# A change to a kernel

A Trainium2 kernel in raw Bass. Each change is traced through the code before it is run; then its result is given, and at the end why.

## The inputs

From the reference program:

~~~python
kernel_name = 'mk_prb_d1_jaxref_r4_306c30'
_drawn_inputs = setup_inputs
def setup_inputs(seed: int=0):
    np.random.seed(seed)
    _w = jnp.asarray
    def _L0_attn_setup():
        import jax, jax.numpy as jnp
        import numpy as np
        import math
        NH, NKV, D = (32, 8, 128)
        def _alibi_slopes(n):
            cp2 = 2 ** math.floor(math.log2(n))
            base = 2.0 ** (-8.0 / cp2)
            slopes = base ** np.arange(1, cp2 + 1, dtype=np.float32)
            if cp2 != n:
                extra_base = 2.0 ** (-4.0 / cp2)
                extra = extra_base ** np.arange(1, 1 + 2 * (n - cp2), 2, dtype=np.float32)
                slopes = np.concatenate([slopes, extra])
            return slopes.astype(np.float32)
        key = jax.random.key(seed)
        k1, k2, k3 = jax.random.split(key, 3)
        B, S, H = (4, 256, 1024)
        qkv_out = NH * D + 2 * NKV * D
        return {'hidden_states': jax.random.normal(k1, (B, S, H), jnp.float32) * 0.02, 'w_qkv': jax.random.normal(k2, (H, qkv_out), jnp.float32) * 0.02, 'w_o': jax.random.normal(k3, (NH * D, H), jnp.float32) * 0.02}
    _L0_attn_in = _L0_attn_setup()
    def _L0_ffn_setup():
        import jax, jax.numpy as jnp
        import numpy as np
        RANKS = (8, 16, 32, 64)
        TOPK = 1
        SCALING = 1.0 / 4
        key = jax.random.key(seed)
        ks = jax.random.split(key, 7)
        D_IN, D_OUT, MAX_R, N_RANKS = (1024, 1024, 64, len(RANKS))
        B_, S_ = (4, 512)
        return {'hidden_states': jax.random.normal(ks[0], (B_, S_, D_IN), jnp.float32), 'W': jax.random.normal(ks[1], (D_OUT, D_IN), jnp.float32) * 0.02, 'b': jax.random.normal(ks[2], (D_OUT,), jnp.float32) * 0.02, 'A': jax.random.normal(ks[3], (MAX_R, D_IN), jnp.float32) * 0.02, 'B': jnp.zeros((D_OUT, MAX_R), jnp.float32) + jax.random.normal(ks[4], (D_OUT, MAX_R), jnp.float32) * 0.02, 'gate_w': jax.random.normal(ks[5], (N_RANKS, D_IN), jnp.float32) * 0.02, 'gate_b': jax.random.normal(ks[6], (N_RANKS,), jnp.float32) * 0.02}
    _L0_ffn_in = _L0_ffn_setup()
    _d = {'L0_attn_hidden_states': _L0_attn_in['hidden_states'], 'L0_attn_w_qkv': _L0_attn_in['w_qkv'], 'L0_attn_w_o': _L0_attn_in['w_o'], 'L0_ffn_W': _L0_ffn_in['W'], 'L0_ffn_b': _L0_ffn_in['b'], 'L0_ffn_A': _L0_ffn_in['A'], 'L0_ffn_B': _L0_ffn_in['B'], 'L0_ffn_gate_w': _L0_ffn_in['gate_w'], 'L0_ffn_gate_b': _L0_ffn_in['gate_b']}
    _x0 = _d['L0_attn_hidden_states']
    _d['L0_attn_hidden_states'] = jax.random.normal(jax.random.fold_in(jax.random.key(seed), 1), (4, 512, 1024), dtype=_x0.dtype)
    del _x0
    return _d
def setup_inputs(seed=0):
    import zlib
    import numpy as np
    out = dict(_drawn_inputs(seed))
    spreads = {}
    factors = {'L0_ffn_b': 3.562, 'L0_ffn_gate_b': 25.518}
    for name, (base, spread) in spreads.items():
        noise = np.random.default_rng([zlib.crc32(name.encode()), seed]).standard_normal(out[name].shape)
        drawn = base * np.exp(spread * noise) if base else spread * noise
        out[name] = jnp.asarray(drawn.astype(out[name].dtype))
    for name, factor in factors.items():
        out[name] = (out[name] * factor).astype(out[name].dtype)
    return out
~~~

## The kernel

This version passes the check below. Parts that the changes do not touch are left out, as marked.

~~~python
from contextlib import ExitStack
import numpy as np
import concourse.bass as bass
from concourse import mybir
ALU = mybir.AluOpType
ACT = mybir.ActivationFunctionType
AX = mybir.AxisListType
F32 = mybir.dt.float32
F32R = mybir.dt.float32r
P = 128
HIDDEN = 1024
HEADS = 32
KV_HEADS = 8
G = HEADS // KV_HEADS
D = 128
BATCH = 4
SEQ = 512
TOKENS = BATCH * SEQ
SCALE = float(D) ** -0.5
EPS = 1e-5
RANKS = (8, 16, 32, 64)
R = max(RANKS)
E = len(RANKS)
MASKED = 1e36
AG = R + E
LK = R + 1
PAIRS = BATCH // 2
TT = 8
KT = 4
QT = SEQ // P
NP = QT * (QT + 1) // 2 * P
OFF = [P * (i * (i + 1) // 2) for i in range(QT)]
TOFF = {0: 0, 1: 512, 3: 896, 2: 1024}
MATRICES = 7
VALUES, KEYS, FFN, Q0, Q1, Q2, Q3 = range(MATRICES)
QUERIES = {Q0: 0, Q1: 1, Q2: 2, Q3: 3}
STEPS = 7
STARTS = (0, 1, 3)
LAST = Q3
TOTAL = PAIRS * MATRICES * STEPS
UNITS = BATCH * HEADS
EARLY = 6
SETS = UNITS // G
PARTS = 2 * STEPS
SHARES = (range(0, 4), range(4, 7), range(7, 11), range(11, 14))
OUT_SUMS = ((0, 3), (0, 2), (0, 6), (0, 4), (1, 3), (1, 2), (1, 6), (1, 4))
SUM_SHARES = (range(0, 3), range(3, 4), range(4, 7), range(7, 8))
GROUPS = KV_HEADS
GROUP_UNITS = SETS // GROUPS * G
CHUNK = 128
CHUNKS = 8 * KV_HEADS
STEP_CHUNKS = (0, 1, 1, 2, 2, 1, 1)
LAST_CHUNKS = (1, 1, 1, 2, 2, 1, 0)
WO_ORDER = (0, 1, 6, 4, 3, 5, 2)
WO_HALVES = (slice(0, 3), slice(3, 7))
WO_PLACES = 11
ACC_PLACES = 3
def block_program(nc, x, w_all, w_o, w_ag, w_lora, gate_b, consts, out):
    with ExitStack() as ctx:
        base = 16512
        def at(name, offset, shape, dt=F32):
            return nc.alloc_sbuf_tensor_at(name, shape, dt, offset=base + offset)
        def sem(name):
            return ctx.enter_context(nc.semaphore(name))
        K = 1024
        x_hi = at("x_hi", 0, [P, STEPS, KT, SEQ], F32R)
        x_lo = at("x_lo", 56 * K, [P, STEPS, KT, SEQ], F32R)
        x_raw = at("x_raw", 56 * K, [P, STEPS, KT, SEQ])
        w_hi = at("w_hi", 112 * K, [P, 3, 1024], F32R)
        w_lo = at("w_lo", 124 * K, [P, 3, 1024], F32R)
        raw = [at(f"raw{i}", (136 + 8 * i) * K, [P, KT * 512]) for i in range(4)]
        res_a = at("res_a", 168 * K, [P, 4, 512])
        res_b = at("res_b", 176 * K, [P, 4, 512])
        res_hi = at("res_hi", 184 * K, [P, 4, 512], F32R)
        lora_hi = at("lora_hi", 184 * K, [P, HIDDEN], F32R)
        lora_lo = at("lora_lo", 188 * K, [P, HIDDEN], F32R)
        lora_raw = at("lora_raw", 176 * K, [P, HIDDEN])
        rows = at("rows", 16 * K, [P, TT, HIDDEN])
        ag_raw = at("ag_raw", 192 * K, [P, 8 * AG])
        ag_hi = at("ag_hi", 192 * K + 2176, [P, 8 * AG], F32R)
        ag_lo = at("ag_lo", 192 * K + 4352, [P, 8 * AG], F32R)
        ag_rows = at("ag_rows", 192 * K + 6528, [P, 1024])
        ag_out = at("ag_out", 192 * K + 10624, [P, TT, AG])
        u_mask = at("u_mask", 192 * K, [P, TT, R])
        u_hi = at("u_hi", 192 * K + 2176, [P, 1024], F32R)
        u_lo = at("u_lo", 192 * K + 6528, [P, 1024], F32R)
        d_hi = at("d_hi", 192 * K, [P, 512], F32R)
        d_lo = at("d_lo", 192 * K + 10624, [P, 512], F32R)
        wp_raw = [at(f"wp_raw{i}", (192 + 2 * i) * K, [P, 4, CHUNK]) for i in range(2)]
        wp = [at("wp_blocks", 196 * K, [P, 3, 2, CHUNK], F32R), at("wp_sums", 199 * K, [P, 4, 2, CHUNK], F32R)]
        rest = 192 * K + 12800
        ident = at("ident", rest, [P, P])
        stats = at("stats", rest + 512, [P, 2, 2, 6])
        moments = at("moments", rest + 640, [P, TT, 2])
        rstd = at("rstd", rest + 704, [P, TT])
        root = at("root", rest + 736, [P, TT])
        newton = at("newton", rest + 768, [P, TT])
        shift = at("shift", rest + 800, [P, TT])
        gbias = at("gbias", rest + 832, [P, E])
        gate_buf = at("gate_buf", rest + 864, [P, 2, TT, E])
        gate_col = at("gate_col", rest + 1120, [P, 10, TT])
        slopes = at("slopes", rest + 1440, [P, HEADS])
        neg_max = at("neg_max", rest + 1568, [P, QT])
        row_sum = at("row_sum", rest + 1600, [P, QT])
        row_inv = at("row_inv", rest + 1632, [P, QT])
        d_mask = at("d_mask", rest + 1664, [P, QT, R])
        q = at("q", 0, [P, 2, 2, SEQ], F32R)
        k = at("k", 8 * K, [P, 2, 2, SEQ], F32R)
        v = at("v", 16 * K, [P, 2, 2, SEQ], F32R)
# ... lines 110 to 114 left out
        pt_lo = at("pt_lo", 76 * K, [P, 2, NP], F32R)
        wo = [at(f"wo{i}", place_ * K, [P, 8, 2, CHUNK], F32R) for i, place_ in enumerate((*range(86, 158, 8), 34, 42))]
        op_hi = at("op_hi", 158 * K, [P, STEPS, 2, P], F32R)
        places = [i * K for i in (177, 178, 179, 54, 55, 32, 33)]
        op_lo = [at(f"op_lo{i}", place_, [P, 2, P], F32R) for i, place_ in enumerate(places)]
        op_raw = [at(f"op_raw{i}", place_, [P, 2, P]) for i, place_ in enumerate(places)]
        op_raw[6] = at("op_last", rest + 1664, [P, 2, P])
        acc = at("acc", 180 * K, [P, ACC_PLACES, 2, HIDDEN])
        qk_s = nc.dram_tensor("qk_s", (BATCH, HEADS + KV_HEADS, P, 2, SEQ), F32).ap()
        v_s = nc.dram_tensor("v_s", (BATCH, KV_HEADS, P, 2, QT, D), F32).ap()
        acc_s = nc.dram_tensor("acc_s", (TOKENS, HIDDEN), F32).ap()
        lora_s = nc.dram_tensor("lora_s", (2, LK, HIDDEN), F32).ap()
        wo_s = nc.dram_tensor("wo_s", (KV_HEADS, STEPS, P, 8, 2, CHUNK), F32).ap()
        banks = [ctx.enter_context(nc.psum_tensor(f"ps{i}", [P, 512], F32)) for i in range(8)]
# ... lines 129 to 132 left out
        SCORES = (3, 2, 1, 0)
# ... lines 134 to 173 left out
        s_lora_s = sem("s_lora_s")
        s_lora_in = sem("s_lora_in")
        s_ag_raw = sem("s_ag_raw")
        s_ag_hi = sem("s_ag_hi")
        s_ag_lo = sem("s_ag_lo")
        s_ag = sem("s_ag")
        s_ag_row = sem("s_ag_row")
        s_agt = sem("s_agt")
        s_ag_out = sem("s_ag_out")
        s_gate = sem("s_gate")
        s_gate_exp = sem("s_gate_exp")
        s_u = sem("s_u")
        s_ut = sem("s_ut")
        s_u_hi = sem("s_u_hi")
        s_u_lo = sem("s_u_lo")
        s_q = [sem(f"s_q{i}") for i in range(2)]
        s_k = [sem(f"s_k{i}") for i in range(2)]
        s_v = [sem(f"s_v{i}") for i in range(2)]
        s_wp_raw = [sem(f"s_wp_raw{i}") for i in range(2)]
        s_wp_sum = sem("s_wp_sum")
        s_wp_hi = sem("s_wp_hi")
        s_wp_lo = sem("s_wp_lo")
        s_wp_out = [sem(f"s_wp_out{i}") for i in range(2)]
        s_wo = [sem(f"s_wo{i}") for i in range(STEPS)]
        s_bias = sem("s_bias")
        s_scores = sem("s_scores")
        s_rest = sem("s_rest")
        s_neg_max = sem("s_neg_max")
        s_exp = sem("s_exp")
        s_inv = sem("s_inv")
        s_probs = sem("s_probs")
        s_pt = sem("s_pt")
        s_pt_hi = sem("s_pt_hi")
        s_pt_lo = sem("s_pt_lo")
        s_o = sem("s_o")
        s_at_raw = sem("s_at_raw")
        s_op_sum = sem("s_op_sum")
# ... lines 211 to 216 left out
        def number(pr, m, st):
            return (pr * MATRICES + m) * STEPS + st
        def place(n):
            return n // (MATRICES * STEPS), n // STEPS % MATRICES, n % STEPS
        def bank_of(n, s):
            return banks[4 * (n % 2) + s]
        def by_act(n):
            _, m, st = place(n)
            return m != FFN and st in (0, 2, 3)
        def drained(n, s):
            before = sum(by_act(i) == by_act(n) for i in range(n))
            return (s_drain_a if by_act(n) else s_drain_v), 4 * before + s + 1
        def split(n, half):
            return 2 * n + half + 1
        def sums(pr, m):
            return 4 * (pr * MATRICES + m)
        def plain(pr, m):
            return pr * (MATRICES - 1) + m - (m > FFN)
        def stored_h(pr, m, i):
            return 16 * (4 * plain(pr, m) + i)
        def stored(pr, m, i):
            return 16 * (2 * (pr * MATRICES + m) + i)
        def stores_h(pr, m, i):
            return stored_h(pr, m, i) + 16 * 3 * (4 * pr + (min(i, 4) if m == VALUES else 4))
        def stores_r(pr, m, i):
            return stored(pr, m, i) + 16 * 3 * (2 * pr + (min(i, 2) if m == VALUES else 2))
        WEIGHT = (0, 1, 0, 3, 2, 1, 3)
        SUM = {2: 3, 3: 1, 4: 2, 5: 4}
        def loaded(pr, m, st):
            g = pr * MATRICES + m
            return 16 * ((2 * g + 2) if st == 6 else (2 * g + 1) if WEIGHT[st] == 3 else g + 1)
        def turned(pr, t):
            return [bank_of(number(pr, VALUES, 0 if t == 0 else 1), c) for c in range(4)]
        def in_tiles(bank):
            return bank[:, :].rearrange("p (k c) -> p k c", k=KT)
        def unit(n):
            return n // (2 * G) % PAIRS, n // GROUP_UNITS, n // G % 2, n % G
        def fills(n):
            s, c = (n - 2) // G - 1, (n - 2) % G
            if s < 0 or s >= SETS:
                return []
            return [(s, part // STEPS, part % STEPS) for part in SHARES[c]]
        def shaped(n):
            s, c = (n - 1) // G - 1, (n - 1) % G
            if not 0 <= s < SETS:
                return s, [], []
            return s, [OUT_SUMS[i] for i in SUM_SHARES[c]], list(SHARES[c])
        def at_blocks(s, tile):
            one, two = at_raw[s % 2]
            first, second = slice(tile * P, (tile + 1) * P), slice((tile + 2) * P, (tile + 3) * P)
            return one[:, :, first], two[:, :, first], one[:, :, second], two[:, :, second]
        def op_source(s, part):
            tile, k = part // STEPS, part % STEPS
            b11, b21, _, b22 = at_blocks(s, tile)
            return {0: b11, 1: b21, 5: b22}.get(k, op_raw[k][:, :, :])
        def op_used(s, part):
            return PARTS * s + part - STEPS + 1
        def jobs(pr, m, st, part):
            if m not in QUERIES:
                return []
            counts = STEP_CHUNKS * QUERIES[m] + (LAST_CHUNKS if m == LAST else STEP_CHUNKS)[:st + 1]
            c = pr * CHUNKS // PAIRS + sum(counts[:-1])
            if counts[-1] == 1:
                return [(c, part)]
            return [(c + part, half) for half in range(2)] if counts[-1] else []
        def wo_place(group, step):
            return (STEPS * group + step) % WO_PLACES
        def used(group, step):
            turn_ = STEPS * group + step - WO_PLACES
            if turn_ < 0:
                return None
            last = SETS // GROUPS * (turn_ // STEPS + 1) - 1
            return PARTS * last + STEPS + turn_ % STEPS + 1
        block = ctx.enter_context(nc.Block())
        @block.sync
        def _(sp):
            sp.dma_start(ident[:, :], consts[:, SEQ:SEQ + P]).then_inc(s_ident, 16)
            def tokens(pr, t):
                if pr:
                    sp.wait_ge(s_bank, 4 * (number(pr - 1, LAST, t + 2) + 1))
                for j in range(2):
                    sp.dma_start(rows[:, 2 * t + j, :],
                                 x[bass.ds((pr * 2 + j) * SEQ + t * P, P), :]).then_inc(s_rows[2 * t + j], 16)
            def weights(pr, m, i, st):
                if st is not None:
                    sp.wait_ge(s_w_lo, split(number(pr, m, 0) + st, 1))
                sp.dma_start(raw[i][:, :], w_all[m, i]).then_inc(s_raw[i], 16)
            def chunk(c):
                sp.dma_start(wp_raw[c % 2][:, :, :], w_o[c]).then_inc(s_wp_raw[c % 2], 16)
            def operands_out(pr, m, st, part):
                if (m, st, part) == (Q0, 0, 0):
                    sp.wait_ge(s_bank, 4 * (number(pr, FFN, STEPS - 1) + 1))
                    chunk(pr * CHUNKS // PAIRS)
                    chunk(pr * CHUNKS // PAIRS + 1)
                for c, half in jobs(pr, m, st, part):
                    sp.wait_ge(s_wp_lo, 2 * c + half + 1)
                    sp.dma_start(wo_s[c // 8, WO_HALVES[half], :, c % 8].rearrange("k p l c -> p k l c"),
                                 wp[half][:, :, :, :].bitcast(F32)).then_inc(s_wp_out[half], 16)
                    if half and c % (CHUNKS // PAIRS) + 2 < CHUNKS // PAIRS:
                        chunk(c + 2)
            def operands_are_out(count):
                for half in range(2):
                    sp.wait_ge(s_wp_out[half], 16 * count)
            tokens(0, 0)
            tokens(0, 1)
            weights(0, 0, 0, None)
            tokens(0, 2)
            tokens(0, 3)
            for i in range(1, 4):
                weights(0, 0, i, None)
            for pr in range(PAIRS):
                for m in range(MATRICES):
                    if m == VALUES:
                        sp.wait_ge(s_xt, 2 * TT * (pr + 1))
                        operands_are_out(CHUNKS // PAIRS * pr)
                        sp.dma_start(ag_raw[:, :], w_ag).then_inc(s_ag_raw, 16)
                    follow = None if pr == PAIRS - 1 and m == MATRICES - 1 else (m + 1) % MATRICES
                    operands_out(pr, m, 0, 0)
                    operands_out(pr, m, 0, 1)
# ... lines 336 to 343 left out
                    sp.dma_start(raw[3][:, :], w_all[m, 3]).then_inc(s_raw[3], 16)
                    if m == LAST and follow is not None:
                        tokens(pr + 1, 0)
                    operands_out(pr, m, 2, 1)
                    operands_out(pr, m, 3, 0)
                    if follow is not None:
                        sp.wait_ge(s_w_lo, split(number(pr, m, 4), 1))
                        sp.dma_start(raw[2][:, :], w_all[follow, 2]).then_inc(s_raw[2], 16)
                        if m == LAST:
                            tokens(pr + 1, 1)
                    operands_out(pr, m, 3, 1)
                    operands_out(pr, m, 4, 0)
                    if follow is not None:
                        sp.wait_ge(s_w_lo, split(number(pr, m, 5), 1))
                        sp.dma_start(raw[1][:, :], w_all[follow, 1]).then_inc(s_raw[1], 16)
                        if m == LAST:
                            tokens(pr + 1, 2)
                    operands_out(pr, m, 4, 1)
                    operands_out(pr, m, 5, 0)
                    if follow is not None:
                        sp.wait_ge(s_w_lo, split(number(pr, m, 6), 1))
                        sp.dma_start(raw[3][:, :], w_all[follow, 3]).then_inc(s_raw[3], 16)
                        if m == LAST:
                            tokens(pr + 1, 3)
                    operands_out(pr, m, 5, 1)
                    operands_out(pr, m, 6, 0)
                    operands_out(pr, m, 6, 1)
            def out_operand(group, step):
                if used(group, step) is not None:
                    sp.wait_ge(s_fill, used(group, step))
                sp.dma_start(wo[wo_place(group, step)][:, :, :, :].bitcast(F32), wo_s[group, WO_ORDER.index(step)]).then_inc(s_wo[step], 16)
            def out_weights(n):
                if n == 1:
                    sp.wait_ge(s_bank, 4 * TOTAL)
                    operands_are_out(CHUNKS)
                if n in range(1, STEPS + 1):
                    out_operand(0, n - 1)
                group, since = n // GROUP_UNITS, n % GROUP_UNITS
                if since == 6 and group:
                    for step in range(4, STEPS):
                        out_operand(group, step)
                if since in range(10, 14) and group + 1 < GROUPS:
                    out_operand(group + 1, since - 10)
            def sums_home(pr, b, t):
                return bass.ds((pr * TT + b * QT + t) * P, P)
            def take_in(p):
                (pr, _, b, _), tile = unit(p // 2 * G), p % 2
                if p >= ACC_PLACES:
                    sp.wait_ge(s_out[p % ACC_PLACES], 32 * (p // ACC_PLACES))
                for half in range(2):
                    sp.dma_start(acc[:, p % ACC_PLACES, half, :], acc_s[sums_home(pr, b, tile + 2 * half), :]
                                 ).then_inc(s_acc_in[p % ACC_PLACES], 16)
            def put_out(p):
                (pr, g, b, _), tile = unit(p // 2 * G), p % 2
                sp.wait_ge(s_acc, STEPS * (p + 1))
                for half in range(2):
                    to = out if g == GROUPS - 1 else acc_s
                    sp.dma_start(to[sums_home(pr, b, tile + 2 * half), :], acc[:, p % ACC_PLACES, half, :]
                                 ).then_inc(s_out[p % ACC_PLACES], 16)
            def sums_in_and_out(n):
                if n == 3:
                    sp.wait_ge(s_store_h, stores_h(2, VALUES, 0))
                    sp.wait_ge(s_store_a, stores_r(2, VALUES, 0))
                    sp.wait_ge(s_store_b, stores_r(2, VALUES, 0))
                if n in range(3, 3 + ACC_PLACES):
                    take_in(n - 3)
                p, due = (n - 10) // 2, (n - 10) % 2 == 0
                if due and 0 <= p < 2 * SETS:
                    put_out(p)
                if not due and 0 <= p < 2 * SETS - ACC_PLACES:
                    take_in(p + ACC_PLACES)
            sp.wait_ge(s_bank, 4 * (number(PAIRS - 1, LAST, 2) + 1))
            for n in range(UNITS):
                pr, g, b, h = unit(n)
# ... lines 418 to 432 left out
                if n == 0:
                    sp.wait_ge(s_bank, 4 * (number(PAIRS - 1, LAST, 4) + 1))
                    sp.dma_start(dist[:, :], consts[:, 0:SEQ]).then_inc(s_dist, 16)
                out_weights(n)
# ... lines 437 to 442 left out
        def _(pool):
# ... lines 444 to 460 left out
            def store(m, pr, i, j, level, source, signal):
                b = pr * 2 + j
                if m == VALUES:
                    for t in range(QT):
                        pool.dma_start(v_s[b, 4 * i:4 * i + 4, :, level, t, :].rearrange("g p d -> p g d"),
                                       source[:, t, :].rearrange("p (g d) -> p g d", g=4)).then_inc(signal, 16)
                    return
                first = (HEADS if m == KEYS else 8 * QUERIES[m]) + 4 * i
                pool.dma_start(qk_s[b, first:first + 4, :, level, :].rearrange("h p c -> p h c"),
                               source).then_inc(signal, 16)
            def block_of(dram, pr, i, j):
                b = pr * 2 + j
                return dram[bass.ds(b * SEQ, SEQ), i * 512:(i + 1) * 512].rearrange("(t p) c -> p t c", p=P)
# ... lines 474 to 519 left out
            def out_sum(s, tile, k):
                b11, b21, b12, b22 = at_blocks(s, tile)
                to = op_raw[k][:, :, :]
                first, second = {3: (b12, b11), 2: (b22, op_raw[3][:, :, :]), 4: (b22, b12),
                                 6: (b21, op_raw[2][:, :, :])}[k]
                if k == 6 and (s or tile):
                    pool.wait_ge(s_op_lo, op_used(s, tile * STEPS + k))
                elif s or tile:
                    pool.wait_ge(s_fill, op_used(s, tile * STEPS + k))
                if k in (2, 6):
                    pool.wait_ge(s_op_sum, len(OUT_SUMS) * s + OUT_SUMS.index((tile, {2: 3, 6: 2}[k])) + 1)
                nc.gpsimd.tensor_tensor(to, first, second, ALU.subtract).then_inc(s_op_sum, 1)
            def out_low(s, part):
                if s or part >= STEPS:
                    pool.wait_ge(s_fill, op_used(s, part))
                pool.wait_ge(s_op_hi, PARTS * s + part + 1)
                nc.gpsimd.tensor_tensor(op_lo[part % STEPS][:, :, :], op_source(s, part),
                                        op_hi[:, part % STEPS].bitcast(F32), ALU.subtract).then_inc(s_op_lo, 1)
            for n in range(UNITS + G + 2):
                s, new_sums, new = shaped(n)
# ... lines 540 to 548 left out
        def _(pe):
            def product(to, st, mv, start, stop):
                (st_hi, st_lo), (mv_hi, mv_lo) = st, mv
                pe.matmul(to, st_hi, mv_hi, start=start, stop=False, skip_group_check=True)
                pe.matmul(to, st_hi, mv_lo, start=False, stop=False, skip_group_check=True)
                return pe.matmul(to, st_lo, mv_hi, start=False, stop=stop, skip_group_check=True)
            def operand(n, kt, s):
                _, m, st = place(n)
                slot, at_ = (2 * n + kt // 2) % 3, 512 * (kt % 2)
                if m in (VALUES, FFN):
                    mine, whole = slice(s * P, (s + 1) * P), slice(at_, at_ + 512)
                    return ((x_hi[:, st, kt, mine], x_lo[:, st, kt, mine]),
                            (w_hi[:, slot, whole], w_lo[:, slot, whole]))
                mine = slice(at_ + s * P, at_ + (s + 1) * P)
                return ((w_hi[:, slot, mine], w_lo[:, slot, mine]),
                        (x_hi[:, st, kt, :], x_lo[:, st, kt, :]))
            def free(n, s):
                if n >= 2:
                    pe.wait_ge(*drained(n - 2, s))
            def weights_ready(n, half):
                pe.wait_ge(s_w_lo, split(n, half))
            def lora(to, s, half, operands):
                mine, cols = slice(s * P, (s + 1) * P), slice(half * 512, (half + 1) * 512)
                u_h, u_l = operands
                return product(to[:, :], (u_h[0:LK, mine], u_l[0:LK, mine]),
                               (lora_hi[0:LK, cols], lora_lo[0:LK, cols]), False, True)
            first_batch, second_batch = [(u_hi[:, j * SEQ:(j + 1) * SEQ], u_lo[:, j * SEQ:(j + 1) * SEQ]) for j in range(2)]
            LORA = {1: (0, first_batch), 4: (1, second_batch), 5: (0, second_batch), 6: (1, (d_hi, d_lo))}
# ... lines 577 to 635 left out
            def first_step(pr):
                turn(pr, 1)
                first_tile(pr, 0)
                turn(pr, 2)
                first_tile(pr, 1)
                turn(pr, 3)
                first_tile(pr, 2)
                first_tile(pr, 3)
# ... lines 644 to 686 left out
            def after_between(pr, m, st):
                if m == KEYS and st == 0:
                    pe.wait_ge(s_ag_row, 2 * pr + 2)
                if m == KEYS and st == 3:
                    pe.wait_ge(s_ag_out, 2 * (pr + 1))
                if m == KEYS + 1 and st == 0:
                    pe.wait_ge(s_u_lo, 3 * (pr + 1))
            def scores(n):
# ... lines 695 to 698 left out
                for c, i in enumerate((3, 2, 0, 1)):
                    if n and i != 1:
                        pe.wait_ge(s_neg_max, QT * (n - 1) + (c + 1 if i else 4))
                    cut, keys = slice(i * P, (i + 1) * P), slice(0, (i + 1) * P)
                    if i == 0:
# ... lines 704 to 712 left out
            def transposes(n):
                pe.wait_ge(s_probs, n + 1)
                if n:
                    pe.wait_ge(s_pt_lo, 3 * n)
                for (to, _, _), blocks in zip(t_banks, (
                        [(0, i) for i in range(4)], [(1, 1), (1, 2), (1, 3), (3, 3)], [(2, 2), (2, 3)])):
                    if to is ps_t1 and n >= 2:
                        pe.wait_ge(s_at_raw, n // 2)
                    for c, (j, i) in enumerate(blocks):
                        last = pe.transpose(to[:, c * P:(c + 1) * P],
                                            probs[:, n % 2, OFF[i] + j * P:OFF[i] + (j + 1) * P], ident[:, :])
                    last.then_inc(s_pt, 1)
            def attend(n):
# ... lines 726 to 729 left out
                if first >= 2:
                    pe.wait_ge(s_at_raw, first // 2)
                for half, js in enumerate(((0, 1), (0, 1, 3, 2))):
                    for j in js:
# ... lines 734 to 780 left out
        def _(act):
            def high(to, source, signal):
                nc.scalar.activation(to, source, ACT.Copy).then_inc(signal, 1)
            def weights(n, half):
# ... lines 785 to 799 left out
            def deviation(pr, t):
                act.wait_ge(s_var, pr * QT + t + 1)
                two = slice(2 * t, 2 * t + 2)
                nc.scalar.activation(root[:, two], root[:, two], ACT.Sqrt).then_inc(s_std, 1)
            def normalised(pr, t):
                act.wait_ge(s_rstd, pr * QT + t + 1)
                for j in range(2):
                    tile = rows[:, 2 * t + j, :]
                    nc.scalar.activation(tile, tile, ACT.Identity, bias=shift[:, 2 * t + j:2 * t + j + 1],
                                         scale=rstd[:, 2 * t + j:2 * t + j + 1]).then_inc(s_xn, 1)
            def turned_tile(pr, t):
                i, mine = pr * QT + t, slice(t * P, (t + 1) * P)
                b11, b21, b12, b22 = (in_tiles(bank) for bank in turned(pr, t))
                act.wait_ge(s_xt, 4 * i + 1)
                high(x_hi[:, 0, :, mine], b11, s_x0_hi)
                for c, (slot, source) in enumerate(((4, b12), (5, b22), (1, b21))):
                    act.wait_ge(s_xt, 4 * i + (3, 4, 2)[c])
                    high(x_raw[:, slot, :, mine], source, s_x_raw)
            def second_tile(pr, t):
                i, mine = pr * QT + t, slice(t * P, (t + 1) * P)
                act.wait_ge(s_x_raw, 3 * i + 3)
                high(x_hi[:, 1, :, mine], x_raw[:, 1, :, mine], s_x1_hi)
            def operands(pr):
                for t in range(1, QT):
                    turned_tile(pr, t)
                    second_tile(pr, t - 1)
                    if t + 2 < QT:
                        deviation(pr, t + 2)
                        normalised(pr, t + 2)
                second_tile(pr, QT - 1)
            def later_operand(pr, m, st, half):
                if m != VALUES or st not in range(1, STEPS - 1):
                    return
                act.wait_ge(s_t, 3 * QT * (pr + 1))
                high(x_hi[:, st + 1, 2 * half:2 * half + 2, :], x_raw[:, st + 1, 2 * half:2 * half + 2, :], s_x_hi)
            def leave(n):
# ... lines 836 to 838 left out
                if st in (0, 2, 3):
# ... lines 840 to 842 left out
                    else:
                        act.wait_ge(s_store_a, stores_r(pr, m, 0 if st == 0 else 1))
                    for s in range(4):
                        act.wait_ge(s_bank, 4 * n + s + 1)
# ... lines 847 to 863 left out
            def gate_parts(pr, m, st):
                if m == VALUES and st == 0 and pr == 0:
                    act.wait_ge(s_lora_raw, 16)
                    high(lora_hi[0:LK, :], lora_raw[0:LK, :], s_lora_hi)
                if m == VALUES and st == 3:
                    act.wait_ge(s_ag_raw, 16 * (pr + 1))
                    high(ag_hi[:, :], ag_raw[:, :], s_ag_hi)
                if m == KEYS and st == 4:
                    act.wait_ge(s_gate, pr + 1)
                    nc.scalar.activation(gate_buf[:, 1], gate_buf[:, 1], ACT.Exp).then_inc(s_gate_exp, 1)
            def gate_ends(pr, m, st):
                if m == KEYS and st == 6:
                    act.wait_ge(s_ut, pr + 1)
                    n = number(pr, m, st)
                    for s, to in enumerate((u_hi[0:R, 0:512], u_hi[0:R, 512:1024], d_hi[0:R, :])):
                        high(to, bank_of(n + 1, s)[0:R, :], s_u_hi)
            def ahead(pr, m, st):
                if m == LAST and pr + 1 < PAIRS:
                    if st == 4:
                        deviation(pr + 1, 0)
# ... lines 884 to 887 left out
                    if st == 6:
                        turned_tile(pr + 1, 0)
                        deviation(pr + 1, 2)
                        normalised(pr + 1, 2)
                if m == LAST and pr + 1 == PAIRS and st == 6:
                    for c in range(QT):
                        exponential(0, c)
            def transposed(n):
                for i, (ps, to, width) in enumerate(t_banks):
                    act.wait_ge(s_pt, 3 * n + i + 1)
                    high(pt_hi[:, n % 2, to:to + width], ps[:, 0:width], s_pt_hi)
            def exponential(n, c):
                i = SCORES[c]
                act.wait_ge(s_neg_max, QT * n + c + 1)
                tile = probs[:, n % 2, OFF[i]:OFF[i] + (i + 1) * P]
                nc.scalar.activation(tile, tile, ACT.Exp, bias=neg_max[:, i:i + 1], scale=-1.0,
                                     accum_out=row_sum[:, i:i + 1]).then_inc(s_exp, 1)
            def outputs(n):
                s = n // G
                act.wait_ge(s_o, (n + 1) // 2)
                if s >= 2:
                    act.wait_ge(s_op_lo, PARTS * (s - 1))
                if n == 3:
                    act.wait_ge(s_store_a, stores_r(2, VALUES, 0))
                    act.wait_ge(s_store_b, stores_r(2, VALUES, 0))
                for half, bank in enumerate(o_banks):
                    last = nc.scalar.activation(at_raw[s % 2][n % G // 2][:, :, half * 2 * P:(half + 1) * 2 * P],
                                                bank[:, :].rearrange("p (u c) -> p u c", u=2), ACT.Copy)
                last.then_inc(s_at_raw, 1)
            def normalise(n):
                act.wait_ge(s_inv, n + 1)
                for i in range(QT):
                    tile = probs[:, n % 2, OFF[i]:OFF[i] + (i + 1) * P]
                    last = nc.scalar.activation(tile, tile, ACT.Copy, scale=row_inv[:, i:i + 1])
                last.then_inc(s_probs, 1)
            def out_high(s, part):
                k = part % STEPS
                if s or part >= STEPS:
                    act.wait_ge(s_fill, op_used(s, part))
                if k in (0, 1, 5):
                    act.wait_ge(s_at_raw, G // 2 * (s + 1))
                else:
                    act.wait_ge(s_op_sum, len(OUT_SUMS) * s + OUT_SUMS.index((part // STEPS, k)) + 1)
                high(op_hi[:, k], op_source(s, part), s_op_hi)
            def job(c, half):
                if c:
                    act.wait_ge(s_wp_out[half], 16 * c)
                if half:
                    act.wait_ge(s_wp_sum, 4 * (c + 1))
                else:
                    act.wait_ge(s_wp_raw[c % 2], 16 * (c // 2 + 1))
                high(wp[half][:, :, 0, :], wp_raw[c % 2][:, 1 - half:4, :], s_wp_hi)
            deviation(0, 0)
            normalised(0, 0)
            deviation(0, 1)
            turned_tile(0, 0)
            normalised(0, 1)
            weights(0, 0)
            weights(0, 1)
            deviation(0, 2)
            normalised(0, 2)
            for pr in range(PAIRS):
                operands(pr)
                for m in range(MATRICES):
                    for st in range(STEPS):
                        n = number(pr, m, st)
                        weights(n + 1, 0)
                        later_operand(pr, m, st, 0)
                        if m or st:
                            leave(n - 1)
                        gate_ends(pr, m, st)
                        later_operand(pr, m, st, 1)
                        for chunk in jobs(pr, m, st, 0):
                            job(*chunk)
                        weights(n + 1, 1)
                        gate_parts(pr, m, st)
                        ahead(pr, m, st)
                        for chunk in jobs(pr, m, st, 1):
                            job(*chunk)
                leave(number(pr, MATRICES - 1, STEPS - 1))
            for n in range(UNITS + G + 2):
# ... lines 969 to 975 left out
                if 1 <= n < UNITS:
                    for c in range(1, QT):
                        exponential(n, c)
                for part in new:
                    out_high(s, part)
                if EARLY <= n < UNITS:
                    normalise(n)
        @block.vector
        def _(dve):
            links = [0]
            def link(ins):
                links[0] += 1
                ins.then_inc(s_link, 1)
                dve.wait_ge(s_link, links[0])
            def low(to, source, high, signal):
                nc.vector.tensor_tensor(to, source, high.bitcast(F32), ALU.subtract).then_inc(signal, 1)
            def weights(n, half):
                if n >= TOTAL:
                    return
                dve.wait_ge(s_w_hi, split(n, half))
                low(w_lo[:, (2 * n + half) % 3, :], raw[WEIGHT[place(n)[2]]][:, half * 1024:(half + 1) * 1024],
                    w_hi[:, (2 * n + half) % 3, :], s_w_lo)
            def deviation(pr, t):
                for j in range(2):
                    dve.wait_ge(s_rows[2 * t + j], 16 * (pr + 1))
                    for half in range(2):
                        last = nc.vector.bn_stats(stats[:, j, half, :],
                                                  rows[:, 2 * t + j, half * 512:(half + 1) * 512])
                link(last)
                for j in range(2):
                    last = nc.vector.bn_aggr(moments[:, 2 * t + j, :], stats[:, j])
                link(last)
                two = slice(2 * t, 2 * t + 2)
                nc.vector.tensor_scalar(root[:, two], moments[:, two, 1], EPS, None, ALU.add).then_inc(s_var, 1)
            def reciprocals(pr, t):
                i = pr * QT + t
                two = slice(2 * t, 2 * t + 2)
                mean, variance = moments[:, two, 0], moments[:, two, 1]
                dve.wait_ge(s_std, i + 1)
                link(nc.vector.reciprocal(rstd[:, two], root[:, two]))
                link(nc.vector.scalar_tensor_tensor(newton[:, two], variance, EPS, rstd[:, two], ALU.add, ALU.mult))
                link(nc.vector.scalar_tensor_tensor(newton[:, two], newton[:, two], -0.5, rstd[:, two], ALU.mult, ALU.mult))
                link(nc.vector.scalar_tensor_tensor(rstd[:, two], newton[:, two], 1.5, rstd[:, two], ALU.add, ALU.mult))
                nc.vector.scalar_tensor_tensor(shift[:, two], mean, -1.0, rstd[:, two], ALU.mult,
                                               ALU.mult).then_inc(s_rstd, 1)
            def turned_tile(pr, t):
                i, mine = pr * QT + t, slice(t * P, (t + 1) * P)
                b11 = in_tiles(turned(pr, t)[0])
                dve.wait_ge(s_x_raw, 3 * i + 1)
                nc.vector.tensor_tensor(x_raw[:, 3, :, mine], x_raw[:, 4, :, mine], b11, ALU.subtract).then_inc(s_t1, 1)
                dve.wait_ge(s_x0_hi, i + 1)
                low(x_lo[:, 0, :, mine], b11, x_hi[:, 0, :, mine], s_x0_lo)
            def second_tile(pr, t):
                i, mine = pr * QT + t, slice(t * P, (t + 1) * P)
                dve.wait_ge(s_x1_hi, i + 1)
                dve.wait_ge(s_t, 3 * i + 3)
                low(x_lo[:, 1, :, mine], x_raw[:, 1, :, mine], x_hi[:, 1, :, mine], s_x1_lo)
            def operands(pr):
                for t in range(1, QT):
                    turned_tile(pr, t)
                    second_tile(pr, t - 1)
                    if t + 2 < QT:
                        deviation(pr, t + 2)
                        reciprocals(pr, t + 2)
                second_tile(pr, QT - 1)
            def later_operand(pr, m, st, half):
                if m != VALUES or st not in range(1, STEPS - 1):
                    return
                dve.wait_ge(s_x_hi, 10 * pr + 2 * (st - 1) + half + 1)
                part = slice(2 * half, 2 * half + 2)
                low(x_lo[:, st + 1, part, :], x_raw[:, st + 1, part, :], x_hi[:, st + 1, part, :], s_x_lo)
            def weight_sums(pr, m, st):
                a11, a12, a21, a22 = (r[:, :] for r in raw)
                g = pr * MATRICES + m
                if st == 0:
                    dve.wait_ge(s_raw[2], 16 * (g + 1))
                    dve.wait_ge(s_raw[3], 16 * (2 * g + 1))
                    nc.vector.tensor_tensor(a22, a21, a22, ALU.add).then_inc(s_sum, 1)
                    dve.wait_ge(s_sum, sums(pr, m) + 1)
                    nc.vector.tensor_tensor(a21, a11, a21, ALU.subtract).then_inc(s_sum, 1)
                    dve.wait_ge(s_w_lo, split(number(pr, m, 0), 1))
                    dve.wait_ge(s_sum, sums(pr, m) + 2)
                    nc.vector.tensor_tensor(a11, a22, a11, ALU.subtract).then_inc(s_sum, 1)
                if st == 1:
                    dve.wait_ge(s_w_lo, split(number(pr, m, 1), 1))
                    dve.wait_ge(s_sum, sums(pr, m) + 3)
                    nc.vector.tensor_tensor(a12, a12, a11, ALU.subtract).then_inc(s_sum, 1)
            def add(res, n, s):
                dve.wait_ge(s_bank, 4 * n + s + 1)
                nc.vector.tensor_tensor(res[:, s, :], bank_of(n, s)[:, :], res[:, s, :], ALU.add).then_inc(s_drain_v, 1)
# ... lines 1066 to 1088 left out
            def results(n):
                pr, m, st = place(n)
                if m == FFN or st not in (1, 4, 5):
                    return
                res = res_b if st == 5 else res_a
                dve.wait_ge(s_res_hi, 3 * plain(pr, m) + {1: 0, 4: 1, 5: 2}[st] + 1)
                low(res[:, :, :], res[:, :, :], res_hi[:, :, :], s_res_lo)
# ... lines 1096 to 1151 left out
            def gate_scores():
                z, d = gate_buf[:, 0], gate_buf[:, 1]
                link(nc.vector.tensor_tensor(z, ag_out[:, :, R:AG],
                                             gbias[:, :].unsqueeze(1).to_broadcast([P, TT, E]), ALU.add))
                link(nc.vector.tensor_reduce(gate_col[:, 0], z, AX.X, ALU.max))
                nc.vector.tensor_tensor(d, z, gate_col[:, 0].unsqueeze(2).to_broadcast([P, TT, E]),
                                        ALU.subtract).then_inc(s_gate, 1)
            def gate_weights(pr):
                p = gate_buf[:, 0]
                e, total, inv, top, rtop, weight, p01, p012 = gate_buf[:, 1], *(gate_col[:, i] for i in range(7))
                dve.wait_ge(s_gate_exp, pr + 1)
                link(nc.vector.tensor_reduce(total, e, AX.X, ALU.add))
                link(nc.vector.reciprocal(inv, total))
                link(nc.vector.tensor_tensor(p, e, inv.unsqueeze(2).to_broadcast([P, TT, E]), ALU.mult))
                nc.vector.tensor_tensor(p01, p[:, :, 0], p[:, :, 1], ALU.max)
                link(nc.vector.tensor_reduce(top, p, AX.X, ALU.max))
                nc.vector.tensor_tensor(p012, p01, p[:, :, 2], ALU.max)
                link(nc.vector.reciprocal(rtop, top))
# ... lines 1170 to 1186 left out
            def bias_of(h):
                nc.vector.tensor_scalar(bias[:, h, :], dist[:, :], slopes[:, h:h + 1], None, ALU.mult).then_inc(s_bias, 1)
            def next_bias(g, h):
                dve.wait_ge(s_bias, (g - 1) * G + h + 1)
                nc.vector.tensor_scalar(bias[:, h, :], bias[:, h, :], slopes[:, g * G + h:g * G + h + 1], None,
                                        ALU.mult).then_inc(s_bias, 1)
            def maxima(n):
# ... lines 1194 to 1197 left out
                for c, i in enumerate(SCORES):
# ... lines 1199 to 1201 left out
                    if i == 1:
                        first = probs[:, n % 2, 0:P]
                        nc.vector.tensor_tensor(first, score_rest, bias[:, h, SEQ - P:SEQ], ALU.add).then_inc(s_rest, 1)
                    if i == 0:
                        dve.wait_ge(s_rest, n + 1)
                        added = to
                    nc.vector.tensor_tensor_reduce(
                        out=to, in0=score_bank[i], in1=added, scale=-SCALE, scalar=3e38,
                        op0=ALU.add, op1=ALU.min, accum_out=neg_max[:, i:i + 1]).then_inc(s_neg_max, 1)
                if b == 1 and pr == PAIRS - 1 and g + 1 < GROUPS:
                    dve.wait_ge(s_neg_max, QT * (n + 1))
                    next_bias(g + 1, h)
            def inverses(n):
                dve.wait_ge(s_exp, QT * (n + 1))
                if n:
                    dve.wait_ge(s_probs, n)
                nc.vector.reciprocal(row_inv[:, :], row_sum[:, :]).then_inc(s_inv, 1)
                if n < EARLY:
                    dve.wait_ge(s_inv, n + 1)
                    for i in range(QT):
                        tile = probs[:, n % 2, OFF[i]:OFF[i] + (i + 1) * P]
                        last = nc.vector.tensor_scalar(tile, tile, row_inv[:, i:i + 1], None, ALU.mult)
                    last.then_inc(s_probs, 1)
            def transposed(n):
                for i, (ps, to, width) in enumerate(t_banks):
                    dve.wait_ge(s_pt_hi, 3 * n + i + 1)
                    low(pt_lo[:, n % 2, to:to + width], ps[:, 0:width], pt_hi[:, n % 2, to:to + width], s_pt_lo)
            def add_fill(s, tile, k):
                p = 2 * s + tile
                f = STEPS * p + k
                half, second = {0: (0, 0), 1: (0, 0), 2: (0, 1), 3: (1, 1), 4: (1, 1), 5: (0, 1), 6: (1, 0)}[k]
                dve.wait_ge(s_acc_in[p % ACC_PLACES], 32 * (p // ACC_PLACES + 1))
                dve.wait_ge(s_fill, f + 1)
                before = f - {1: 1, 4: 1, 5: 3}.get(k, 7)
                if before >= 0:
                    dve.wait_ge(s_acc, before + 1)
                to = acc[:, p % ACC_PLACES, second, half * 512:(half + 1) * 512]
                nc.vector.tensor_tensor(to, fill[f % 2][:, :], to, ALU.add).then_inc(s_acc, 1)
            def job(c, half):
                dve.wait_ge(s_wp_hi, 2 * c + half + 1)
                if half:
                    dve.wait_ge(s_wp_sum, 4 * (c + 1))
                low(wp[half][:, :, 1, :], wp_raw[c % 2][:, 1 - half:4, :], wp[half][:, :, 0, :], s_wp_lo)
                if half:
                    return
                a21, a11, a12, a22 = (wp_raw[c % 2][:, i, :] for i in range(4))
                nc.vector.tensor_tensor(a21, a11, a21, ALU.subtract).then_inc(s_wp_sum, 1)
                dve.wait_ge(s_wp_lo, 2 * c + 1)
                dve.wait_ge(s_wp_sum, 4 * c + 1)
                nc.vector.tensor_tensor(a22, a22, a21, ALU.subtract).then_inc(s_wp_sum, 1)
                dve.wait_ge(s_wp_sum, 4 * c + 2)
                nc.vector.tensor_tensor(a12, a12, a22, ALU.subtract).then_inc(s_wp_sum, 1)
                nc.vector.tensor_tensor(a11, a22, a11, ALU.add).then_inc(s_wp_sum, 1)
            deviation(0, 0)
            reciprocals(0, 0)
            deviation(0, 1)
            reciprocals(0, 1)
            turned_tile(0, 0)
            weights(0, 0)
            weights(0, 1)
            deviation(0, 2)
            reciprocals(0, 2)
            for pr in range(PAIRS):
                operands(pr)
                for m in range(MATRICES):
                    for st in range(STEPS):
# ... lines 1268 to 1277 left out
                        later_operand(pr, m, st, 1)
                        for chunk in jobs(pr, m, st, 0):
                            job(*chunk)
                        weights(n + 1, 1)
                        if st == 0:
                            weight_sums(pr, m, st)
                        gate_parts(pr, m, st)
                        ahead(pr, m, st)
                        for chunk in jobs(pr, m, st, 1):
                            job(*chunk)
                leave(number(pr, MATRICES - 1, STEPS - 1))
            for n in range(UNITS + G + 2):
# ... lines 1290 to 1300 left out
def constants():
    row = np.arange(P)[:, None]
    rel = row - (np.arange(SEQ)[None, :] - (SEQ - P))
    dist = np.where(rel >= 0, np.sqrt(np.maximum(rel, 0).astype(np.float32)), np.float32(MASKED))
    slopes = np.float32(2.0 ** (-8.0 / HEADS)) ** np.arange(1, HEADS + 1, dtype=np.float32)
    ratios = slopes.astype(np.float64)
    ratios[G:] = ratios[G:] / ratios[:-G]
    ratios[:G] /= -SCALE
    rows = np.broadcast_to(ratios, (P, HEADS))
    return np.concatenate([dist, np.eye(P), rows], axis=1).astype(np.float32)
def blocks(matrix):
    return matrix.reshape(2, KT, P, 2, 512).transpose(3, 0, 2, 1, 4).reshape(4, P, KT * 512)
def chunks(matrix):
    by = matrix.reshape(GROUPS, 2, 2, P, 2, 4, CHUNK).transpose(0, 2, 5, 3, 4, 1, 6)
    four = np.stack([by[..., half, pair, :] for half, pair in ((1, 0), (0, 0), (0, 1), (1, 1))], axis=4)
    return four.reshape(CHUNKS, P, 4, CHUNK)
def kernel(L0_attn_hidden_states, L0_attn_w_qkv, L0_attn_w_o, L0_ffn_W, L0_ffn_b, L0_ffn_A, L0_ffn_B,
# ... lines 1318 to 1336 left out
    args = [nc.dram_tensor(n, a.shape, F32, kind="ExternalInput").ap() for n, a in arrays.items()]
    out = nc.dram_tensor("out", (TOKENS, HIDDEN), F32, kind="ExternalOutput").ap()
# ... lines 1339 to 1342 left out
~~~

## The check

Each version is built for the chip and then run in the instruction-level simulator with its race detector on. The run must end, and the outputs must be finite and agree with the reference within bounds. A version can fail by a data race, a semaphore race, a deadlock, NaN or inf, wrong values, a read of memory that it has not written, or a refusal by the build. The simulator fills memory that was never written with NaN and refuses most reads of bytes that still belong to an earlier tile.

## Change 1, to the kernel above

~~~diff
--- before.py
+++ after.py
@@ -49,8 +49,8 @@
 GROUP_UNITS = SETS // GROUPS * G
 CHUNK = 128
 CHUNKS = 8 * KV_HEADS
-STEP_CHUNKS = (0, 1, 1, 2, 2, 1, 1)
-LAST_CHUNKS = (1, 1, 1, 2, 2, 1, 0)
+STEP_HALVES = (0, 1, 1, 1, 1, 1, 2, 2, 2, 2, 1, 1, 1, 0)
+WP_PLACES = 3
 WO_ORDER = (0, 1, 6, 4, 3, 5, 2)
 WO_HALVES = (slice(0, 3), slice(3, 7))
 WO_PLACES = 11
@@ -86,9 +86,9 @@
         u_lo = at("u_lo", 192 * K + 6528, [P, 1024], F32R)
         d_hi = at("d_hi", 192 * K, [P, 512], F32R)
         d_lo = at("d_lo", 192 * K + 10624, [P, 512], F32R)
-        wp_raw = [at(f"wp_raw{i}", (192 + 2 * i) * K, [P, 4, CHUNK]) for i in range(2)]
-        wp = [at("wp_blocks", 196 * K, [P, 3, 2, CHUNK], F32R), at("wp_sums", 199 * K, [P, 4, 2, CHUNK], F32R)]
-        rest = 192 * K + 12800
+        rest = 205 * K
+        wp_raw = [at(f"wp_raw{i}", (192 + 2 * i) * K, [P, 4, CHUNK]) for i in range(WP_PLACES)]
+        wp = [at("wp_blocks", 198 * K, [P, 3, 2, CHUNK], F32R), at("wp_sums", 201 * K, [P, 4, 2, CHUNK], F32R)]
         ident = at("ident", rest, [P, P])
         stats = at("stats", rest + 512, [P, 2, 2, 6])
         moments = at("moments", rest + 640, [P, TT, 2])
@@ -189,7 +189,7 @@
         s_q = [sem(f"s_q{i}") for i in range(2)]
         s_k = [sem(f"s_k{i}") for i in range(2)]
         s_v = [sem(f"s_v{i}") for i in range(2)]
-        s_wp_raw = [sem(f"s_wp_raw{i}") for i in range(2)]
+        s_wp_raw = [sem(f"s_wp_raw{i}") for i in range(WP_PLACES)]
         s_wp_sum = sem("s_wp_sum")
         s_wp_hi = sem("s_wp_hi")
         s_wp_lo = sem("s_wp_lo")
@@ -274,11 +274,8 @@
         def jobs(pr, m, st, part):
             if m not in QUERIES:
                 return []
-            counts = STEP_CHUNKS * QUERIES[m] + (LAST_CHUNKS if m == LAST else STEP_CHUNKS)[:st + 1]
-            c = pr * CHUNKS // PAIRS + sum(counts[:-1])
-            if counts[-1] == 1:
-                return [(c, part)]
-            return [(c + part, half) for half in range(2)] if counts[-1] else []
+            first = CHUNKS // PAIRS * 2 * pr + sum(STEP_HALVES) * QUERIES[m] + sum(STEP_HALVES[:2 * st + part])
+            return [(i // 2, i % 2) for i in range(first, first + STEP_HALVES[2 * st + part])]
         def wo_place(group, step):
             return (STEPS * group + step) % WO_PLACES
         def used(group, step):
@@ -302,18 +299,18 @@
                     sp.wait_ge(s_w_lo, split(number(pr, m, 0) + st, 1))
                 sp.dma_start(raw[i][:, :], w_all[m, i]).then_inc(s_raw[i], 16)
             def chunk(c):
-                sp.dma_start(wp_raw[c % 2][:, :, :], w_o[c]).then_inc(s_wp_raw[c % 2], 16)
+                sp.dma_start(wp_raw[c % WP_PLACES][:, :, :], w_o[c]).then_inc(s_wp_raw[c % WP_PLACES], 16)
             def operands_out(pr, m, st, part):
                 if (m, st, part) == (Q0, 0, 0):
                     sp.wait_ge(s_bank, 4 * (number(pr, FFN, STEPS - 1) + 1))
-                    chunk(pr * CHUNKS // PAIRS)
-                    chunk(pr * CHUNKS // PAIRS + 1)
+                    for i in range(WP_PLACES):
+                        chunk(pr * CHUNKS // PAIRS + i)
                 for c, half in jobs(pr, m, st, part):
                     sp.wait_ge(s_wp_lo, 2 * c + half + 1)
                     sp.dma_start(wo_s[c // 8, WO_HALVES[half], :, c % 8].rearrange("k p l c -> p k l c"),
                                  wp[half][:, :, :, :].bitcast(F32)).then_inc(s_wp_out[half], 16)
-                    if half and c % (CHUNKS // PAIRS) + 2 < CHUNKS // PAIRS:
-                        chunk(c + 2)
+                    if half and c % (CHUNKS // PAIRS) + WP_PLACES < CHUNKS // PAIRS:
+                        chunk(c + WP_PLACES)
             def operands_are_out(count):
                 for half in range(2):
                     sp.wait_ge(s_wp_out[half], 16 * count)
@@ -935,8 +932,8 @@
                 if half:
                     act.wait_ge(s_wp_sum, 4 * (c + 1))
                 else:
-                    act.wait_ge(s_wp_raw[c % 2], 16 * (c // 2 + 1))
-                high(wp[half][:, :, 0, :], wp_raw[c % 2][:, 1 - half:4, :], s_wp_hi)
+                    act.wait_ge(s_wp_raw[c % WP_PLACES], 16 * (c // WP_PLACES + 1))
+                high(wp[half][:, :, 0, :], wp_raw[c % WP_PLACES][:, 1 - half:4, :], s_wp_hi)
             deviation(0, 0)
             normalised(0, 0)
             deviation(0, 1)
@@ -1241,10 +1238,10 @@
                 dve.wait_ge(s_wp_hi, 2 * c + half + 1)
                 if half:
                     dve.wait_ge(s_wp_sum, 4 * (c + 1))
-                low(wp[half][:, :, 1, :], wp_raw[c % 2][:, 1 - half:4, :], wp[half][:, :, 0, :], s_wp_lo)
+                low(wp[half][:, :, 1, :], wp_raw[c % WP_PLACES][:, 1 - half:4, :], wp[half][:, :, 0, :], s_wp_lo)
                 if half:
                     return
-                a21, a11, a12, a22 = (wp_raw[c % 2][:, i, :] for i in range(4))
+                a21, a11, a12, a22 = (wp_raw[c % WP_PLACES][:, i, :] for i in range(4))
                 nc.vector.tensor_tensor(a21, a11, a21, ALU.subtract).then_inc(s_wp_sum, 1)
                 dve.wait_ge(s_wp_lo, 2 * c + 1)
                 dve.wait_ge(s_wp_sum, 4 * c + 1)
~~~

### Trace

**Step 1, the hunks in order.**
1. Constants: `STEP_HALVES` (14 entries) and `WP_PLACES = 3` replace `STEP_CHUNKS` and `LAST_CHUNKS`.
2. SBUF: `rest` moves to 205K, a third `wp_raw` is at 196K, `wp_blocks` moves to 198K and `wp_sums` to 201K.
3. `s_wp_raw` becomes three semaphores.
4. `jobs` counts halves and may split a chunk over parts and steps.
5. `chunk` and `operands_out` use modulus 3, prime three chunks and refill `c + 3`.
6. ACT `job`: place and wait value use `WP_PLACES`.
7. DVE `job`: place uses `WP_PLACES`.

**Step 2, space.** `wp_raw` is 4·128·4 = 2048 bytes each, giving 192K–198K. `wp_blocks` is 3·2·128·4 = 3072, ending at 201K. `wp_sums` is 4096, ending at 205K, exactly `rest`. The last printed tensors at `rest + 1664` (`d_mask`, `op_last`) are 1024 bytes, ending at rest + 2688. In bytes: 16512 + 209920 + 2688 = 229120. The Trainium skill's SBUF page gives 224 KiB active per partition, 229376. That leaves 256 bytes. Lines 110 to 114 are left out, so their tensors cannot be added.

**Step 3, do the moved buffers meet a live neighbour?** `ag_out` is 8·68·4 = 2176 bytes at 192K + 10624, ending at 192K + 12800. `d_lo` ends at 192K + 12672. Both lie below `rest`, but `wp_sums` now covers all of their bytes, and place 2 lies over `u_hi`. First overwrite: SP runs `sp.wait_ge(s_bank, 4 * (number(pr, FFN, STEPS - 1) + 1))` before the three loads, so the FFN matmuls that read `u_*` and `d_*` have finished. ACT's first write of `wp[0]` waits for `s_wp_raw[c % WP_PLACES]`. Its first write of `wp[1]` waits for `s_wp_sum`, which DVE raises only after `s_wp_hi`. Both chain back to that bank wait. The gate reads of `ag_out` precede the making of `u_*`, which those matmuls needed. No overlap is left unordered by the printed lines.

**Step 4, the reverse direction.** In pair 1, `ag_raw` is loaded over place 0 after `operands_are_out(CHUNKS // PAIRS * pr)`, that is 16·32 on both `s_wp_out`. A store was issued only after `s_wp_lo`, so reads of `wp_raw` and stores of `wp` are over. `ag_hi` follows `s_ag_raw`, and the later gate tensors follow from it. In the attention phase `acc` covers 180K–204K. Its first `take_in` is at n = 3, after `operands_are_out(CHUNKS)` at n = 1 in the same SP program. That closes this direction too.

**Step 5, job numbering.** `STEP_HALVES` sums to 0+1+1+1+1+1+2+2+2+2+1+1+1+0 = 16, eight chunks per query matrix. Four matrices make 32 chunks, equal to `CHUNKS // PAIRS`. Pair 0, Q0: index 0 at (0,1), 1 at (1,0), 4 at (2,1), 5 and 6 at (3,0), 7 and 8 at (3,1), 11 and 12 at (4,1), 13 at (5,0), 15 at (6,0). Q1 starts at 16, hence chunk 8. Pair 1 starts at 64, hence chunk 32. The last is 64 + 48 + 15 = 127, chunk 63 half 1. Every half occurs once, in order, so `2 * c + half + 1` still matches `s_wp_hi` and `s_wp_lo`.

**Step 6, the three places.** Pair 0 primes chunks 0, 1, 2; after half 1 of c = 0..28 come 3..31. Pair 1 primes 32, 33, 34 in places 2, 0, 1. Waits `16 * (c // WP_PLACES + 1)`: c = 0 needs 16, c = 3 needs 32. For c = 32, place 2 has had 2, 5, …, 29 (ten loads), and 16·11 is right. For c = 63, place 0, 16·22 is right. Could two loads on one semaphore be in flight, so that 16 comes from a mix? `chunk(c + 3)` is issued after `s_wp_lo >= 2 * c + 2`, and DVE got there only after load c had landed. Across the pair boundary, `operands_are_out(32)` covers chunks 29, 30, 31. One load per semaphore at a time.

**Step 7, refill against readers.** The last readers of `wp_raw[c % 3]` are ACT's and DVE's half 1. DVE waits for `s_wp_hi` before its `low`, whose completion is the count SP awaits. The four `s_wp_sum` operations ended earlier, since both engines wait for `4 * (c + 1)` before half 1.

**Step 8, mixed parts.** At (3,0) chunk 2 half 1 is followed by chunk 3 half 0. They use `wp[1]` with place 2 and `wp[0]` with place 0, so they share no bytes. DVE's sums for chunk 3 wait for `4 * c + 1` = 13, after the 12 of chunks 0–2. Issue order is not relied on for these values. The `wp_out` wait: index 6 (c = 3, half 0) needs 48 on `s_wp_out[0]`, the stores of chunks 0–2. Index 4, the latest, was stored from part (2,1).

**Step 9, can the shifted schedule close a cycle?** Each job needs the store of the index two before it. With two per part, that index is in the previous part: (4,0) holds 9 and 10 and needs 7 and 8 from (3,1). SP blocks on `tokens(pr + 1, 0)` before `operands_out(2, 1)`, but that waits for LAST step 2's matmuls, whose weights were prepared in iteration 1. For (0,1), DVE first runs `weights(n + 1, 1)` on `raw[1]`, loaded in the preceding matrix before `operands_out(4, 1)`. No cycle appears there.

**Step 10, the new tail.** In LAST a job now falls at (6,0), where the old table had none. SP must pass it before loading q, k and `dist`, which the early work of unit 0 needs. On ACT, part-0 jobs stand before `ahead`, where `exponential(0, c)` waits, so the job does not depend on those loads; DVE likewise has the part-0 job before `ahead`. It does follow `leave(n - 1)`, which needs step 5's banks. Whether PE asks for unit 0's loads before step 5 ends is in lines left out. In pair 0 the next tokens are issued before `operands_out(5, 1)`, so `turned_tile(pr + 1, 0)` is not starved.

**Step 11, operands.** Every instruction keeps its engine, shape and dtype, and only SBUF addresses change, all multiples of 4. The third place is filled by its own DMA before its first read, gated by `s_wp_raw[2]`.

**Step 12, weighing.** No printed line yields a fault. The riskiest new access is the refill `chunk(c + WP_PLACES)`, closed by `sp.wait_ge(s_wp_lo, 2 * c + half + 1)`. The residual risks are the 256-byte margin and the hidden PE order around the (6,0) job. The forecast is a pass.

Verdict before the run: it passes the check (chance of passing: 86 in 100).

### Result

The version passed the check. It also gave the right result on a Trainium2 chip.

## Why change 1 passed

A near version read memory that it had not written, or went out of bounds:

~~~text
RuntimeError: Attempt to read data for sbuf tensor ident_80 (id: 37) accessed memory that's potentially conflicting with
  - wp_sums_79 (line 62, 
~~~

From that version to this one:

~~~diff
--- before.py
+++ after.py
@@ -90,5 +90,4 @@
         wp_raw = [at(f"wp_raw{i}", (192 + 2 * i) * K, [P, 4, CHUNK]) for i in range(WP_PLACES)]
         wp = [at("wp_blocks", 198 * K, [P, 3, 2, CHUNK], F32R), at("wp_sums", 201 * K, [P, 4, 2, CHUNK], F32R)]
-        rest = 192 * K + 12800
         ident = at("ident", rest, [P, P])
         stats = at("stats", rest + 512, [P, 2, 2, 6])
~~~

The place most easily broken is the boundary between the enlarged `wp` area and the tensors placed from `rest`. With `WP_PLACES = 3`, `wp_sums` starts at 201K (205824) and takes 4·2·128·4 = 4096 bytes, so it ends at 209920. `rest = 205 * K` is also 209920: `ident` begins exactly where `wp_sums` ends.

The near version differs only by a later `rest = 192 * K + 12800`, placed after `wp` and before `ident`. That is 209408, and `ident` takes 512 bytes, so all of it (209408 to 209920) lay over the last 512 bytes of `wp_sums`. The message names this pair: a read of `ident` conflicting with `wp_sums`. In the kernel before the change `wp_sums` ended at 203K (207872), 1536 bytes below `rest`.

`ident` is loaded by one printed DMA at the start and read in `transposes` during attention, after the `wp_sums` writes. The deciding rule comes from the code's offsets and the message: bytes that are still to be read through one tensor must not be written through another, unless they are written again through the first before that read. Moving `rest` up by 512 bytes still fits: the last printed tensors end at 229120, against the 229376 bytes per partition of the Trainium skill's SBUF page.

The trace in hindsight. Step 2 decided it: `wp_sums` ends at 205K, "exactly `rest`". Recounted, its 229120 and the 256-byte margin are right.

One side claim is false. Step 9 says "With two per part, that index is in the previous part". Part (3,0) holds indices 5 and 6; index 5 needs index 3, stored in (2,0), two parts earlier. It is still an earlier part, so no cycle follows.

Steps 2 and 10 rested partly on left-out lines (110 to 114; `leave` and the PE order). The pass settles, for the simulator, the hidden tensors' fit and the (6,0) job; the right result on the chip supports the same there.

To carry over. When a change enlarges buffers at fixed offsets and moves the base of the tensors that follow, compute each end in bytes against the base value in force where the next tensor is placed, since a later reassignment of that base undoes the move.
